# A change to a kernel

A Trainium2 kernel in raw Bass. Each change is traced through the code before it is run; then its result is given, and at the end why.

## The inputs

From the reference program:

~~~python
kernel_name = 'mk_adaln_d1_jaxref_r8_c17eb3'
~~~

The reference program's inputs, by name, type and shape:

~~~text
L0_attn_x: float32 [2, 512, 256]
L0_attn_Wq: float32 [256, 256]
L0_attn_Wk: float32 [256, 256]
L0_attn_Wv: float32 [256, 256]
L0_attn_Wo: float32 [256, 256]
L0_attn_conv_w: float32 [256, 1, 4]
L0_attn_conv_b: float32 [256]
L0_attn_Wig: float32 [256, 256]
L0_attn_big: float32 [256]
L0_attn_Wog: float32 [256, 256]
L0_attn_bog: float32 [256]
L0_attn_Wg: float32 [256, 16]
L0_attn_bg: float32 [16]
L0_attn_vnw: float32 [16]
L0_attn_vnb: float32 [16]
L0_attn_mnw: float32 [16]
L0_attn_mnb: float32 [16]
L0_attn_gnw: float32 [256]
L0_attn_gnb: float32 [256]
L0_attn_ln1w: float32 [256]
L0_attn_ln1b: float32 [256]
L0_attn_ln2w: float32 [256]
L0_attn_ln2b: float32 [256]
L0_attn_Wgate: float32 [256, 1024]
L0_attn_Wval: float32 [256, 1024]
L0_attn_Wout: float32 [1024, 256]
L0_ffn_gate_weight: float32 [16, 256]
L0_ffn_gate_up_weights: float32 [16, 352, 256]
L0_ffn_down_weights: float32 [16, 256, 176]
L0_ffn_shared_gate_up: float32 [704, 256]
L0_ffn_shared_down: float32 [256, 352]
L0_c: float32 [2, 256]
L0_wmod: float32 [256, 1536]
~~~

## The kernel

This version passes the check below. Parts that the changes do not touch are left out, as marked.

~~~python
import concourse.bass as bass
from concourse import mybir
from contextlib import ExitStack
FP32 = mybir.dt.float32
FP32R = mybir.dt.float32r
ALU = mybir.AluOpType
ACT = mybir.ActivationFunctionType
AX = mybir.AxisListType
P = 128
NB = 2
T = 512
C = 256
KC = C // P
NT = T // P
NH, HD = 16, 16
KCONV = 4
PAD = KCONV - 1
FF = 1024
NF = FF // P
NE, FE = 16, 176
NG = NE + 1
HIDDEN = NE * FE + 2 * FE
NM = -(-HIDDEN // P)
WM = 2 * KC * P + C
TOPK = 4
EPS = 1e-5
LN_HALF = -0.6931471805599453
COLS = ["ln1w", "ln1b", "cw0", "cw1", "cw2", "cw3", "cb", "big", "bg", "bog", "gnw", "gnb", "ln2w", "ln2b"]
ONCE = ["vnw", "vnb", "mnw", "mnb"]
NPAR = 2 * len(COLS) + len(ONCE)
MATS = ["q", "k", "ig", "v", "ga", "og", "o"]
LOG_SET, SILU_SET = "natural_log_exp_and_others", "silu_and_others"
LEAD = 8
NQ = NM + LEAD
SLOTS = 4
NCH_FF, NCH_OUT = 4, 2
NR = NE * FE // P
ALL = 2
GATES = 3
ORDER = [NR, NR + 1, *range(6), NR + 2, *range(6, NR)]
def tile_of(q):
    return ORDER[q % NM]
def step_of(b, i):
    return i + LEAD * b
def gated_tile(b, i):
    return tile_of(step_of(b, i)) < NR
def gate_number(b, i):
    return sum(gated_tile(b, j) for j in range(i))
def gate_pieces(t):
    edges = sorted({t * P, (t + 1) * P, *(e * FE for e in range(NE + 1) if t * P < e * FE < (t + 1) * P)})
    return [(a // FE, a - t * P, b - t * P) for a, b in zip(edges, edges[1:])]
TENSOR_PLAN = """
# ... lines 53 to 59 stand in the diff
"""
POOL_PLAN = """
    vcentre wsm.0 wsm.1 wsm.2 wsm.3 wsm.4 wsm.5 wsm.6 chunkhi.0 chunk.0 sqq.0 chunkhi.1 chunk.1 rstd.0.2 rstd.1.0 rstd.1.1 sqq.1 sqk.1 sqv.1 chunkhi.2 chunk.2 rstd.1.2 chunkhi.3 chunk.3 chunkhi.4 chunk.4 chunkhi.5 chunk.5 rstd.0.3 rstd.1.3 elow.0 elow.1 elow.2 elow.3 elow.4 elow.5 elow.6 elow.7
"""
def plan(text):
    for step in text.split():
        name, *args = step.split(".")
        yield name, [int(a) for a in args]
def adaln_block_kernel(nc, x, cT, wmod, par, wsm, wff, wout, wgate, wmoe, sel, mats, out):
    ctx = ExitStack()
    with ctx:
        def sb(name, shape, dt=FP32):
            return ctx.enter_context(nc.sbuf_tensor(name, shape, dt))
        def sem(name):
            return ctx.enter_context(nc.semaphore(name))
        mats_sb = sb("mats_sb", [P, 3, P])
        ident, blk, cen = (mats_sb[:, i, :] for i in range(3))
        par_sb = sb("par_sb", [P, NPAR])
        half = sb("half", [P, NPAR])
        wg_sb = sb("wg_sb", [P, KC, NE])
        cT_sb = sb("cT_sb", [P, KC * NB])
        cs = sb("cs", [P, KC * NB])
        cB = sb("cB", [P, KC * NB, P])
        const = sb("const", [P, 6])
        mod = sb("mod", [P, NB, 3, C])
        modc = sb("modc", [P, 2 * KC, NB])
        gbc = sb("gbc", [P, KC, NB])
        gbtmp = sb("gbtmp", [P, KC, NB])
        gtmp = sb("gtmp", [P, 2, C])
        wsm_hi = sb("wsm_hi", [P, KC, len(MATS) * C], FP32R)
        wsm_lo = sb("wsm_lo", [P, KC, len(MATS) * C], FP32R)
        wff_hi = sb("wff_hi", [P, KC, 2 * FF], FP32R)
        wff_lo = sb("wff_lo", [P, KC, 2 * FF], FP32R)
        wout_hi = sb("wout_hi", [P, NF, C], FP32R)
        wout_lo = sb("wout_lo", [P, NF, C], FP32R)
        stage = sb("stage", [P, 2, 1024])
        wT = sb("wT", [NE, NB, T])
        w_rows = nc.dram_tensor("w_rows", (NB, NE, T), FP32)
# ... lines 98 to 100 left out
        W = [[sb(f"w{b}_{i}", [P, KC, T]) for i in range(7)] for b in range(NB)]
        a_hi = [sb(f"a_hi{b}", [P, KC, T], FP32R) for b in range(NB)]
        a_lo = [sb(f"a_lo{b}", [P, KC, T], FP32R) for b in range(NB)]
        b_hi = [sb(f"b_hi{b}", [P, KC, T], FP32R) for b in range(NB)]
        b_lo = [sb(f"b_lo{b}", [P, KC, T], FP32R) for b in range(NB)]
        st = [sb(f"st{b}", [P, NT, 6]) for b in range(NB)]
        mv = [sb(f"mv{b}", [P, NT, 2]) for b in range(NB)]
        rr = [sb(f"rr{b}", [P, NT]) for b in range(NB)]
        top8 = [sb(f"top8{b}", [P, NT, 8]) for b in range(NB)]
        sc = [sb(f"sc{b}", [P, NT, NE + 4]) for b in range(NB)]
        rep = [sb(f"rep{b}", [P, NT, NE + 4]) for b in range(NB)]
        sums = [sb(f"sums{b}", [P, NT]) for b in range(NB)]
        wres = [sb(f"wres{b}", [P, NT, NE]) for b in range(NB)]
        gate_b = [sb(f"gate_b{b}", [P, GATES, T]) for b in range(NB)]
        PS = [ctx.enter_context(nc.psum_tensor(f"ps{i}", [P, 2, T], FP32)) for i in range(4)]
        PA = lambda b: PS[2 * b]
        PB = lambda b: PS[2 * b + 1]
        H1, CV = PS[2], PS[3]
        tok = lambda ps: ps[:, :, :].rearrange("p a (t c) -> p (a t) c", c=C)
        k_home = [PA(0), W[1][2]]
        v_home = [PB(0), W[1][3]]
        wmod_raw = [W[0][2 + i] for i in range(3)]
        wsm_raw = [W[1][3 + i] for i in range(4)]
        v_raw = wsm_raw[MATS.index("v") // 2][:, :, MATS.index("v") % 2 * C:(MATS.index("v") % 2 + 1) * C]
        def col(name, c=0, of=None):
            j = 2 * COLS.index(name) + c if name in COLS else 2 * len(COLS) + ONCE.index(name)
            return (par_sb if of is None else of)[:, j:j + 1]
        def mat(w, name, k, m):
            o = MATS.index(name) * C + m * P
            return w[:, k, o:o + P]
        f32 = lambda ap: ap.bitcast(FP32)
        def tiles(p):
            return range(NT) if p == ALL else range(2 * p, 2 * p + 2)
        def parts(b, p):
            return 2 * b + p + 1 if p < ALL else 2 * b + 1
        S = {}
        def s(name):
            return S[name]
        for name in (
            "cT_in par_in x_again out_done "
            "cs_ready cB_ready const_ready par_half "
# ... lines 142 to 148 stand in the diff
            "gated out_hi out_lo wo_psum wo_sb tw_psum tw_used var2 rstd2 hn2_ready t2_psum h2_full h2_hi h2_lo "
            "g_psum v2_psum silu_done prod_done hid_hi hid_lo down_done acc_sb tm_psum tm_used "
            "var3 rstd3 hn3_ready t3_psum h3_full h3_lo lg_psum lg_sub exp_done wres_ready wt_psum wt_ready "
            "dve_order act_order pool_order moe_hi moe_ready msum_psum msum_sb msum_dve mt_psum y_ready"
        ).split():
            S[name] = sem(name)
        x_in = [sem(f"x_in{i}") for i in range(NB + 1)]
        wmod_in = [sem(f"wmod_in{i}") for i in range(3)]
        for name in "sqk_ready sqv_ready".split():
            for b in range(NB):
                S[f"{name}{b}"] = sem(f"{name}{b}")
        for name in "mg_psum mu_psum msilu mprod mgated mhi mlo mdown".split():
            for b in range(NB):
                S[f"{name}{b}"] = sem(f"{name}{b}")
        stage_in = [sem(f"stage_in{i}") for i in range(2)]
        wsm_in = [sem(f"wsm_in{i}") for i in range(4)]
        raw_in = [sem(f"raw_in{i}") for i in range(2)]
        w_rows_in = [sem(f"w_rows_in{b}") for b in range(NB)]
        gate_in = [[sem(f"gate_in{b}_{g}") for g in range(GATES)] for b in range(NB)]
        CH = [("ff", i) for i in range(NCH_FF)] + [("out", i) for i in range(NCH_OUT)]
        def chunk(c):
            kind, i = CH[c]
            slot = stage[:, c % 2, :]
            if kind == "ff":
                return (slot.rearrange("p (k n) -> p k n", k=KC), wff_hi[:, :, i * 512:(i + 1) * 512],
                        wff_lo[:, :, i * 512:(i + 1) * 512])
            return (slot.rearrange("p (f n) -> p f n", n=C), wout_hi[:, 4 * i:4 * i + 4, :],
                    wout_lo[:, 4 * i:4 * i + 4, :])
        def raw_slot(j):
            return W[1][4 + j][:, :, :].rearrange("p a n -> p (a n)")[:, 0:WM]
        flat = {id(w): w[:, :, :].rearrange("p k n -> p (k n)") for w in (wsm_hi, wsm_lo)}
        def mw(w, j, o=0, n=WM):
            return flat[id(w)][:, j * WM + o:j * WM + o + n]
        def mgu(w, j, k, which):
            return mw(w, j, (2 * k + which) * P, P)
        def mdn(w, j, m):
            return mw(w, j, 2 * KC * P + m * P, P)
        block = ctx.enter_context(nc.Block())
        @block.sync
        def _(sp):
            def load_wsm(i):
                n = min(2 * C, len(MATS) * C - i * 2 * C)
                sp.dma_start(wsm_raw[i][:, :, 0:n], wsm[:, :, i * 2 * C:i * 2 * C + n]).then_inc(wsm_in[i], 16)
# ... lines 192 to 212 left out
            for n, (kind, i) in enumerate(CH):
# ... lines 214 to 216 left out
                sp.dma_start(chunk(n)[0], src).then_inc(stage_in[n % 2], 16)
            for b in range(NB):
                sp.wait_ge(s("gated"), KC * (b + 1))
# ... lines 220 to 251 left out
        def _(pool):
            n = [0]
            def link(ins):
                ins.then_inc(s("pool_order"), 1)
                n[0] += 1
                pool.wait_ge(s("pool_order"), n[0])
# ... lines 258 to 279 left out
            def square(b, dst, src, given, ready, count, raw):
# ... lines 281 to 285 left out
                for c in range(KC):
                    pool.wait_ge(s(given), count + c + 1)
                    nc.gpsimd.tensor_tensor(W[b][dst][:, c, :], W[b][src][:, c, :], W[b][src][:, c, :],
                                            ALU.mult).then_inc(s(ready), 1)
            on_pool = [args[0] for name, args in plan(POOL_PLAN) if name == "chunkhi"]
            def chunk_high(c):
                pool.wait_ge(stage_in[c % 2], 16 * (c // 2 + 1))
                raw, hi, _ = chunk(c)
                nc.gpsimd.tensor_copy(hi, raw).then_inc(s("chunk_hi_pool"), 1)
            def chunk_low(c):
                raw, hi, lo = chunk(c)
# ... lines 297 to 301 left out
            def rstd(b, i):
                pool.wait_ge(s(f"var{i}"), parts(b, ALL) if i < 2 else b + 1)
                link(nc.gpsimd.tensor_scalar(rr[b][:, :], mv[b][:, :, 1], EPS, None, ALU.add))
                nc.gpsimd.tensor_tensor(rr[b][:, :], rr[b][:, :], const[:, 5:6].broadcast_to([P, NT]),
                                        ALU.pow).then_inc(s("rstd_b1" if i < 2 else f"rstd{i}"), 1)
# ... lines 307 to 309 left out
            steps = {
                "sqq": lambda b: square(b, 4, 1, "q_used", "sqq_ready", KC * b, 4),
                "sqk": lambda b: square(b, 5, 2, "k_used", f"sqk_ready{b}", 0, 6),
                "sqv": lambda b: square(b, 6, 3, "v_used", f"sqv_ready{b}", 0, 7),
                "wsm": wsm_low, "vcentre": centre_v, "chunkhi": chunk_high, "chunk": chunk_low, "rstd": rstd, "elow": moe_low,
# ... lines 315 to 320 left out
        def _(act):
            n = [0]
            loaded = [None]
            def link(ins):
                ins.then_inc(s("act_order"), 1)
                n[0] += 1
                act.wait_ge(s("act_order"), n[0])
# ... lines 328 to 330 left out
                    loaded[0] = name
            eps, tiny, epstiny, lnhalf, one = (const[:, i:i + 1] for i in range(5))
            def rsqrt(out, in_, bias, scale=1.0, bias2=0.0):
                table(LOG_SET)
                link(nc.scalar.activation(out, in_, ACT.Ln, bias=bias, scale=scale))
                return nc.scalar.activation(out, out, ACT.Exp, scale=-0.5, bias=bias2)
            table(SILU_SET)
            act.wait_ge(s("cT_in"), 16)
            nc.scalar.activation(cs[:, :], cT_sb[:, :], ACT.Silu).then_inc(s("cs_ready"), 1)
            act.wait_ge(s("const_ready"), 1)
            table(LOG_SET)
            def to_high_and_full(b, hi, full, ps, scale, bias, ready):
                for c in range(KC):
                    nc.scalar.activation(full(c), ps[:, c, :], ACT.Identity, scale=scale(c), bias=bias(c))
                    nc.scalar.activation(hi[:, c, :], ps[:, c, :], ACT.Identity, scale=scale(c),
                                         bias=bias(c)).then_inc(s(ready), 1)
            def wsm_high(m):
                if MATS[m] == "v":
                    act.wait_ge(s("vcentred"), 1)
                else:
                    act.wait_ge(wsm_in[m // 2], 32 if m // 2 == 3 else 16)
                nc.scalar.activation(wsm_hi[:, :, m * C:(m + 1) * C],
                                     wsm_raw[m // 2][:, :, (m % 2) * C:(m % 2 + 1) * C],
                                     ACT.Copy).then_inc(s("wsm_hi_ready"), 1)
            def shift(b):
                act.wait_ge(s("mod_shift"), b + 1)
                nc.scalar.activation(mod[:, b, 1, :], PB(0)[:, 0, C:2 * C], ACT.Identity, bias=one)
                nc.scalar.activation(mod[:, b, 0, :], PB(0)[:, 0, 0:C], ACT.Copy).then_inc(s("mod_shift_sb"), 1)
            def rstd(b, i, p):
                t = tiles(p)
                act.wait_ge(s(f"var{i}"), parts(b, p))
                rsqrt(rr[b][:, t[0]:t[-1] + 1], mv[b][:, t[0]:t[-1] + 1, 1], eps).then_inc(s(f"rstd{i}"), 1)
            def h1hi(b, c):
                act.wait_ge(s("par_in"), 32)
                act.wait_ge(s("t1_psum"), 3 if b else 2)
                nc.scalar.activation(a_hi[b][:, c, :], H1[:, c, :], ACT.Identity, scale=col("ln1w", c),
                                     bias=col("ln1b", c)).then_inc(s("h1_hi"), 1)
            def h1(b, c):
# ... lines 369 to 374 stand in the diff
            def q(b):
                for m in range(KC):
                    act.wait_ge(s("q_psum"), KC * b + m + 1)
                    nc.scalar.activation(W[b][1][:, m, :], (PB(0) if b == 0 else CV)[:, m, :],
                                         ACT.Copy).then_inc(s("q_used"), 1)
            def k(b):
                for m in range(KC):
                    act.wait_ge(s("k_psum"), KC * b + m + 1)
                    nc.scalar.activation(k_home[b][:, m, :], CV[:, m, :], ACT.Copy).then_inc(s("k_used"), 1)
            def v(b):
                act.wait_ge(s("wsm_ready"), 2)
                for m in range(KC):
                    act.wait_ge(s("v_psum"), KC * b + m + 1)
                    nc.scalar.activation(v_home[b][:, m, :], CV[:, m, :], ACT.Copy).then_inc(s("v_used"), 1)
            def sqk(b):
                if b:
                    act.wait_ge(s("wsm_ready"), 6)
                for c in range(KC):
                    act.wait_ge(s("k_psum"), KC * b + c + 1)
                    nc.scalar.activation(W[b][5][:, c, :], k_home[b][:, c, :], ACT.Square).then_inc(s(f"sqk_ready{b}"), 1)
            def sqv(b):
                if b:
                    act.wait_ge(s("wsm_ready"), 7)
                for c in range(KC):
                    act.wait_ge(s("v_psum"), KC * b + c + 1)
                    nc.scalar.activation(W[b][6][:, c, :], v_home[b][:, c, :], ACT.Square).then_inc(s(f"sqv_ready{b}"), 1)
            def xconv(b):
                table(SILU_SET)
                if b:
                    act.wait_ge(s("v_used"), KC)
                else:
                    act.wait_ge(s("mod_gate_sb"), NB)
                    act.wait_ge(s("modc_ready"), 1)
                for c in range(KC):
                    act.wait_ge(s("conv_ready"), KC * b + c + 1)
                    link(nc.scalar.activation(CV[:, c, :], W[b][0][:, c, :], ACT.Silu))
                    nc.scalar.activation(b_hi[b][:, c, :], CV[:, c, :], ACT.Copy).then_inc(s("x_hi"), 1)
            def tanh_half(b, dst, ps, bias, given, ready):
                table(SILU_SET)
                for c in range(KC):
                    act.wait_ge(s(given), KC * b + c + 1)
                    nc.scalar.activation(dst[:, c, :], ps[:, c, :], ACT.Tanh, scale=0.5,
                                         bias=col(bias, c, of=half)).then_inc(s(ready), 1)
            def ig(b):
                act.wait_ge(s("par_half"), 1)
                tanh_half(b, W[b][0], H1, "big", "ig_psum", "ig_tanh")
            def ga(b):
                act.wait_ge(s("par_half"), 1)
                tanh_half(b, gm[b], CV, "bg", "ga_psum", "ga_tanh")
            def og(b):
                act.wait_ge(s("a1_done"), KC * (b + 1))
                tanh_half(b, W[b][0], CV, "bog", "og_psum", "og_tanh")
            def rk(b):
                table(LOG_SET)
                for c in range(KC):
                    act.wait_ge(s("ssk_psum"), KC * b + c + 1)
                    rsqrt(W[b][5][:, c, :], H1[:, c, :], tiny, scale=float(HD),
                          bias2=lnhalf).then_inc(s("rk_ready"), 1)
            def rv(b):
                table(LOG_SET)
                for c in range(KC):
                    act.wait_ge(s("ssv_psum"), KC * b + c + 1)
                    rsqrt(W[b][6][:, c, :], H1[:, c, :], eps).then_inc(s("rv_ready"), 1)
            def sqm(b):
# ... lines 439 to 441 left out
            def rm(b):
# ... lines 443 to 446 left out
            def sqo(b):
# ... lines 448 to 450 left out
            def ro(b):
# ... lines 452 to 455 left out
            def gated(b):
                for c in range(KC):
                    act.wait_ge(s("gated"), KC * b + c + 1)
                    nc.scalar.activation(a_hi[b][:, c, :], PA(b)[:, c, :], ACT.Copy).then_inc(s("out_hi"), 1)
            def wo(b):
# ... lines 461 to 463 left out
            def h2hi(b, c):
                act.wait_ge(s("t2_psum"), b + 1)
                nc.scalar.activation(b_hi[b][:, c, :], PB(b)[:, c, :], ACT.Identity, scale=col("ln2w", c),
                                     bias=col("ln2b", c)).then_inc(s("h2_hi"), 1)
            def h2(b, c):
                act.wait_ge(s("h2_hi"), KC * b + c + 1)
                nc.scalar.activation(PB(b)[:, c, :], PB(b)[:, c, :], ACT.Identity, scale=col("ln2w", c),
                                     bias=col("ln2b", c)).then_inc(s("h2_full"), 1)
            def silu(b, f):
# ... lines 473 to 476 left out
            def hid(b, f):
# ... lines 478 to 481 left out
                nc.scalar.activation(a_hi[b][:, f % 2, :], W[b][2][:, f % 2, :], ACT.Copy).then_inc(s("hid_hi"), 1)
            def acc(b):
                act.wait_ge(s("h2_lo"), KC * (b + 1))
                act.wait_ge(s("down_done"), (b + 1) * NF)
                for c in range(KC):
                    nc.scalar.activation(W[b][3][:, c, :], PB(b)[:, c, :], ACT.Copy).then_inc(s("acc_sb"), 1)
            def h3(b):
                act.wait_ge(s("modc_ready"), 1)
                act.wait_ge(s("t3_psum"), b + 1)
                to_high_and_full(b, b_hi[b], lambda c: W[b][3][:, c, :], PB(b),
                                 lambda c: modc[:, KC + c, b:b + 1], lambda c: modc[:, c, b:b + 1], "h3_full")
            def exp(b):
                table(LOG_SET)
                act.wait_ge(s("lg_sub"), b + 1)
                nc.scalar.activation(rep[b][:, :, 0:NE], rep[b][:, :, 0:NE], ACT.Exp).then_inc(s("exp_done"), 1)
            def chunk_high(c):
                act.wait_ge(stage_in[c % 2], 16 * (c // 2 + 1))
                raw, hi, _ = chunk(c)
                nc.scalar.activation(hi, raw, ACT.Copy).then_inc(s("chunk_hi"), 1)
            def moe_high(q):
                if q == 0:
                    act.wait_ge(s("wo_psum"), KC * NB)
                act.wait_ge(raw_in[q % 2], 16 * (q // 2 + 1))
                if 0 <= q - SLOTS < NM - 1:
                    act.wait_ge(s("mdown0"), q - SLOTS + 1)
                if q - SLOTS == NM - 1:
                    act.wait_ge(s("msum_psum"), KC)
                if q - SLOTS >= LEAD:
                    act.wait_ge(s("mdown1"), q - SLOTS - LEAD + 1)
                nc.scalar.activation(mw(wsm_hi, q % SLOTS), raw_slot(q % 2), ACT.Copy).then_inc(s("moe_hi"), 1)
            def moe_silu(b, i):
                table(SILU_SET)
                act.wait_ge(s(f"mg_psum{b}"), i + 1)
                nc.scalar.activation(W[b][1][:, i % 2, :], PS[2 * b + 1][:, 0, :], ACT.Silu).then_inc(s(f"msilu{b}"), 1)
            def moe_hid(b, i):
                act.wait_ge(s(f"mgated{b}"), i + 1)
                if i >= 2:
                    act.wait_ge(s(f"mdown{b}"), i - 1)
                nc.scalar.activation(a_hi[b][:, i % 2, :], W[b][3][:, i % 2, :], ACT.Copy).then_inc(s(f"mhi{b}"), 1)
            def moe(b, i):
# ... lines 522 to 528 stand in the diff
                "h3": h3, "exp": exp, "ehigh": lambda b, q: moe_high(q), "esilu": moe_silu, "ehid": moe_hid,
            }
            for name, args in plan(SCALAR_PLAN):
                steps[name](*args)
            def sum_out(b):
                act.wait_ge(s("gbc_ready"), 1)
                act.wait_ge(s("msum_psum"), KC * b + 1)
                nc.scalar.activation(W[b][0][:, 0, :], PS[2 * b][:, 0, :], ACT.Copy,
                                     scale=gbc[:, 0, b:b + 1]).then_inc(s("msum_sb"), 1)
            for q in range(LEAD, NQ):
                if q < NM:
                    moe(0, q)
                if q + 2 < NQ:
                    moe_high(q + 2)
                moe(1, q - LEAD)
                if q == NM:
                    sum_out(0)
            sum_out(1)
        @block.vector
        def _(dve):
            n = [0]
            def done(ins):
                ins.then_inc(s("dve_order"), 1)
                n[0] += 1
                return n[0]
            def link(ins):
                dve.wait_ge(s("dve_order"), done(ins))
            def stats(b, rows, ready, p=ALL):
                for t in tiles(p):
                    at = done(nc.vector.bn_stats(st[b][:, t, :], rows[:, t, :]))
                dve.wait_ge(s("dve_order"), at)
                for t in tiles(p):
                    last = nc.vector.bn_aggr(mv[b][:, t, :], st[b][:, t, :])
                last.then_inc(s(ready), 1)
            def normalise(b, dst, rows, p=ALL):
                for t in tiles(p):
                    last = nc.vector.tensor_scalar(dst[:, t, :], rows[:, t, :], mv[b][:, t, 0:1], rr[b][:, t:t + 1],
                                                   ALU.subtract, ALU.mult)
                return last
# ... lines 568 to 572 left out
            def minus_high(lo, full, hi, c, given, b, ready):
                dve.wait_ge(s(given), KC * b + c + 1)
                nc.vector.tensor_tensor(lo[:, c, :], full, f32(hi[:, c, :]), ALU.subtract).then_inc(s(ready), 1)
# ... lines 576 to 579 left out
            def scaled0(b, p):
# ... lines 581 to 585 left out
                for t in tiles(p):
                    at["scaled", b, p] = done(nc.vector.scalar_tensor_tensor(
                        tok(W[b][1])[:, t, :], tok(W[b][0])[:, t, :], mv[b][:, t, 0:1], mod[:, b, 1, :] if b else PA(0)[:, 0, 0:C],
                        ALU.subtract, ALU.mult))
            def shifted(b, p):
                dve.wait_ge(s("rstd_b1" if b else "rstd0"), 1 if b else p + 1)
                if b == 0:
                    dve.wait_ge(s("mod_shift"), 1)
                dve.wait_ge(s("dve_order"), at["scaled", b, p])
                for t in tiles(p):
                    at["shifted", b, p] = done(nc.vector.scalar_tensor_tensor(
                        hm[b][:, t, :], tok(W[b][1])[:, t, :], rr[b][:, t:t + 1], mod[:, b, 0, :] if b else PA(0)[:, 1, 0:C],
                        ALU.mult, ALU.add))
            def var1(b, p):
                dve.wait_ge(s("dve_order"), at["shifted", b, p])
                stats(b, hm[b], "var1", p)
            def hn1(b, p):
                dve.wait_ge(s("rstd_b1" if b else "rstd1"), 2 if b else p + 1)
                normalise(b, tok(W[b][1]), hm[b], p).then_inc(s("hn_ready"), 1)
            def vsum():
                dve.wait_ge(wsm_in[MATS.index("v") // 2], 16)
                vw = v_raw.rearrange("p k (h d) -> p k h d", d=HD)
                link(nc.vector.tensor_reduce(vmean[:, :].rearrange("p (k h) -> p k h", k=KC), vw, AX.X, ALU.add))
                nc.vector.tensor_scalar(vmean[:, :], vmean[:, :], 1.0 / HD, None, ALU.mult).then_inc(s("vsum_ready"), 1)
            def scaled():
                dve.wait_ge(s("par_in"), 32)
                nc.vector.tensor_scalar(half[:, :], par_sb[:, :], 0.5, None, ALU.mult).then_inc(s("par_half"), 1)
            def modc_():
                dve.wait_ge(s("mod_chan"), 3)
                part = CV[:, 0, 0:3 * KC * NB].rearrange("p (j b) -> p j b", b=NB)
                nc.vector.tensor_copy(modc[:, 0:KC, :], part[:, 0:KC, :])
                at["gbc"] = done(nc.vector.tensor_copy(gbc[:, :, :], part[:, 2 * KC:3 * KC, :]))
                nc.vector.tensor_scalar(modc[:, KC:2 * KC, :], part[:, KC:2 * KC, :], 1.0, None,
                                        ALU.add).then_inc(s("modc_ready"), 1)
            def signed_floor(g, sign):
                link(nc.vector.tensor_scalar(sign, g, 0.0, 2.0, ALU.is_ge, ALU.mult))
                link(nc.vector.tensor_scalar(sign, sign, -1.0, None, ALU.add))
                link(nc.vector.tensor_tensor(g, g, sign, ALU.mult))
                return nc.vector.scalar_tensor_tensor(g, g, 0.25, sign, ALU.max, ALU.mult)
            def gbc_():
                dve.wait_ge(s("dve_order"), at["gbc"])
                signed_floor(gbc[:, :, :], gbtmp[:, :, :]).then_inc(s("gbc_ready"), 1)
            def h1lo(b, c):
# ... lines 629 to 636 stand in the diff
                                                         ALU.mult, ALU.add)
                    if k:
                        link(ins)
                    else:
                        ins.then_inc(s("conv_ready"), 1)
            def xlo(b, c):
                minus_high(b_lo[b], CV[:, c, :], b_hi[b], c, "x_hi", b, "x_lo")
            def a1(b):
                for c in range(KC):
                    dve.wait_ge(s(f"sqk_ready{b}"), c + 1)
                    dve.wait_ge(s("ig_tanh"), KC * b + c + 1)
                    nc.vector.scalar_tensor_tensor(k_home[b][:, c, :], W[b][0][:, c, :], 1.0, k_home[b][:, c, :],
                                                   ALU.add, ALU.mult).then_inc(s("a1_done"), 1)
            def gamma(b):
                dve.wait_ge(s("ga_tanh"), KC * (b + 1))
                nc.vector.tensor_scalar(gm[b][:, :, :], gm[b][:, :, :], 0.5, 0.5,
                                        ALU.mult, ALU.add).then_inc(s("gamma_ready"), 1)
            def modg(b):
                dve.wait_ge(s("mod_gate_sb"), b + 1)
                at["modg", b] = done(signed_floor(mod[:, b, 2, :], gtmp[:, b, :]))
            def uk(b):
                if b == 0:
                    dve.wait_ge(s("mod_shift"), NB)
                for c in range(KC):
                    dve.wait_ge(s("a1_done"), KC * b + c + 1)
                    dve.wait_ge(s("rk_ready"), KC * b + c + 1)
                    at["uk", b, c] = done(nc.vector.tensor_tensor(W[b][2][:, c, :], k_home[b][:, c, :], W[b][5][:, c, :],
                                                                  ALU.mult))
            def uv(b):
                if b == 0:
                    dve.wait_ge(s("mod_gate"), NB)
                    dve.wait_ge(s("mod_chan"), 3)
                for c in range(KC):
                    dve.wait_ge(s("rv_ready"), KC * b + c + 1)
                    at["uv", b, c] = done(nc.vector.scalar_tensor_tensor(
                        v_home[b][:, c, :], v_home[b][:, c, :], col("vnw"), W[b][6][:, c, :], ALU.mult, ALU.mult))
                for c in range(KC):
                    dve.wait_ge(s("dve_order"), at["uv", b, c])
                    dve.wait_ge(s("dve_order"), at["uk", b, c])
                    nc.vector.scalar_tensor_tensor(W[b][3][:, c, :], v_home[b][:, c, :], col("vnb"), W[b][2][:, c, :],
                                                   ALU.add, ALU.mult).then_inc(s("u_ready"), 1)
            def mem(b):
                dve.wait_ge(s("gamma_ready"), b + 1)
                for c in range(KC):
# ... lines 681 to 683 left out
                    nc.vector.tensor_tensor_scan(PB(b)[:, c, :], gm[b][:, c, :], PA(b)[:, c, :], 0.0,
                                                 ALU.mult, ALU.add).then_inc(s("mem_ready"), 1)
            def o1(b):
                at = [0] * KC
                for c in range(KC):
                    dve.wait_ge(s("rm_ready"), KC * b + c + 1)
                    at[c] = done(nc.vector.scalar_tensor_tensor(PB(b)[:, c, :], PB(b)[:, c, :], col("mnw"),
                                                                W[b][5][:, c, :], ALU.mult, ALU.mult))
                    dve.wait_ge(s("dve_order"), at[c])
                    nc.vector.scalar_tensor_tensor(W[b][3][:, c, :], PB(b)[:, c, :], col("mnb"), W[b][1][:, c, :],
                                                   ALU.add, ALU.mult).then_inc(s("o1_ready"), 1)
            def osig(b):
                dve.wait_ge(s("og_tanh"), KC * (b + 1))
                done(nc.vector.tensor_scalar(W[b][0][:, :, :], W[b][0][:, :, :], 0.5, 0.5, ALU.mult, ALU.add))
            def gated(b):
                at = [0] * KC
                for c in range(KC):
                    dve.wait_ge(s("ro_ready"), KC * b + c + 1)
                    at[c] = done(nc.vector.scalar_tensor_tensor(PA(b)[:, c, :], PA(b)[:, c, :], col("gnw", c),
                                                                W[b][6][:, c, :], ALU.mult, ALU.mult))
                    dve.wait_ge(s("dve_order"), at[c])
                    nc.vector.scalar_tensor_tensor(PA(b)[:, c, :], PA(b)[:, c, :], col("gnb", c),
                                                   W[b][0][:, c, :], ALU.add, ALU.mult).then_inc(s("gated"), 1)
            def sqe(b):
                for c in range(KC):
                    dve.wait_ge(s("sqq_ready"), KC * b + c + 1)
                    dve.wait_ge(s("sqo_ready"), KC * b + c + 1)
                    nc.vector.scalar_tensor_tensor(W[b][6][:, c, :], W[b][4][:, c, :], EPS * HD, W[b][6][:, c, :],
                                                   ALU.mult, ALU.add).then_inc(s("sqe_ready"), 1)
            def outlo(b):
                for c in range(KC):
                    minus_high(a_lo[b], PA(b)[:, c, :], a_hi[b], c, "out_hi", b, "out_lo")
            def wo(b):
                dve.wait_ge(s("tw_psum"), b + 1)
                nc.vector.tensor_tensor(hm[b][:, :, :], hm[b][:, :, :], tok(PA(b)), ALU.add).then_inc(s("tw_used"), 1)
# ... lines 719 to 724 left out
            def h2lo(b):
                for c in range(KC):
                    minus_high(b_lo[b], PB(b)[:, c, :], b_hi[b], c, "h2_full", b, "h2_lo")
            def prod(b, f):
# ... lines 729 to 731 left out
                nc.vector.tensor_tensor(W[b][2][:, f % 2, :], W[b][1][:, f % 2, :], PA(b)[:, 1, :],
                                        ALU.mult).then_inc(s("prod_done"), 1)
            def hidlo(b, f):
                i = b * NF + f
                dve.wait_ge(s("hid_hi"), i + 1)
                nc.vector.tensor_tensor(a_lo[b][:, f % 2, :], W[b][2][:, f % 2, :], f32(a_hi[b][:, f % 2, :]),
                                        ALU.subtract).then_inc(s("hid_lo"), 1)
            def sum3(b):
                dve.wait_ge(s("tm_psum"), b + 1)
                nc.vector.tensor_tensor(hm[b][:, :, :], hm[b][:, :, :], tok(PA(b)), ALU.add).then_inc(s("tm_used"), 1)
            def gated3(b):
                dve.wait_ge(s("tm_used"), b + 1)
                dve.wait_ge(s("dve_order"), at["modg", b])
                at["gated3", b] = done(nc.vector.tensor_tensor(hm[b][:, :, :], hm[b][:, :, :], per_token(b, 2),
                                                               ALU.mult))
            def plus_x(b):
                dve.wait_ge(s("x_again"), 16 * (b + 1))
                dve.wait_ge(s("dve_order"), at["gated3", b])
                at["x", b] = done(nc.vector.tensor_tensor(hm[b][:, :, :], hm[b][:, :, :], tok(W[b][0]), ALU.add))
# ... lines 751 to 756 left out
            def h3lo(b):
                for c in range(KC):
                    minus_high(b_lo[b], W[b][3][:, c, :], b_hi[b], c, "h3_full", b, "h3_lo")
# ... lines 760 to 767 left out
            def topk(b):
                dve.wait_ge(s("exp_done"), b + 1)
                link(nc.vector.tensor_reduce(sums[b][:, :], rep[b][:, :, 0:NE], AX.X, ALU.add))
                link(nc.vector.reciprocal(sums[b][:, :], sums[b][:, :]))
                link(nc.vector.tensor_tensor(sc[b][:, :, 0:NE], rep[b][:, :, 0:NE],
                                             sums[b][:, :].unsqueeze(2).broadcast_to([P, NT, NE]), ALU.mult))
# ... lines 774 to 776 left out
                link(nc.vector.tensor_copy(top8[b][:, :, TOPK:8], sc[b][:, :, NE:NE + 4]))
# ... lines 778 to 780 left out
                nc.vector.scalar_tensor_tensor(wres[b][:, :, :], rep[b][:, :, 0:NE], 0.0, sc[b][:, :, 0:NE],
                                               ALU.is_lt, ALU.mult).then_inc(s("wres_ready"), 1)
# ... lines 783 to 785 left out
            def moe_gated(b, i):
# ... lines 787 to 789 left out
                if gated_tile(b, i):
# ... lines 791 to 795 left out
                    nc.vector.tensor_tensor(first[:, j, :], W[b][1][:, j, :], gate_b[b][:, n % GATES, :],
                                            ALU.mult).then_inc(s(f"mprod{b}"), 1)
                    dve.wait_ge(s(f"mprod{b}"), n + 1)
                dve.wait_ge(s(f"mu_psum{b}"), i + 1)
                nc.vector.tensor_tensor(W[b][3][:, j, :], first[:, j, :], up_bank, ALU.mult).then_inc(s(f"mgated{b}"), 1)
            def moe_lo(b, i):
                j = i % 2
                dve.wait_ge(s(f"mhi{b}"), i + 1)
                nc.vector.tensor_tensor(a_lo[b][:, j, :], W[b][3][:, j, :], f32(a_hi[b][:, j, :]),
# ... lines 805 to 808 left out
            steps = {
                "var0": var0, "scaled0": scaled0, "shifted": shifted, "var1": var1, "hn1": hn1, "vsum": vsum, "scaled": scaled, "modc": modc_, "gbc": gbc_,
                "h1lo": h1lo, "conv": conv, "xlo": xlo, "a1": a1, "gamma": gamma, "modg": modg, "uk": uk, "uv": uv, "mem": mem,
                "o1": o1, "osig": osig, "sqe": sqe, "gated": gated, "outlo": outlo, "wo": wo, "var2": var2, "hn2": hn2, "h2lo": h2lo,
# ... lines 813 to 817 left out
            def sum_out(b):
                dve.wait_ge(s("gbc_ready"), 1)
                dve.wait_ge(s("msum_psum"), KC * b + 2)
                nc.vector.tensor_scalar(W[b][0][:, 1, :], PS[2 * b][:, 1, :], gbc[:, 1, b:b + 1], None,
                                        ALU.mult).then_inc(s("msum_dve"), 1)
            def finish(b):
                for t in range(NT):
                    dve.wait_ge(s("mt_psum"), NT // 2 * b + t // 2 + 1)
                    nc.vector.tensor_tensor(hm[b][:, t, :], hm[b][:, t, :], tok(PS[2 * b + 1])[:, t, :],
                                            ALU.add).then_inc(s("y_ready"), 1)
# ... lines 828 to 838 left out
        def _(pe):
# ... lines 840 to 903 left out
            def scale():
# ... lines 905 to 910 left out
            def shift(b):
# ... lines 912 to 920 left out
            def t1(b, p):
# ... lines 922 to 925 left out
                to_channels(H1, tok(W[b][1]), p).then_inc(s("t1_psum"), 1)
            def gate(b):
# ... lines 928 to 941 left out
            def q(b):
# ... lines 943 to 946 left out
                small_high("q", b, CV if b else PB(0), a_hi[b], "h1_hi")
            def qlo(b):
                small_low("q", b, CV if b else PB(0), a_lo[b], "h1_lo", "q_psum")
            def k(b):
                if b:
                    pe.wait_ge(s("q_used"), KC * (b + 1))
                else:
                    pe.wait_ge(s("var1"), parts(0, 1))
                small_high("k", b, CV if b else PA(0), a_hi[b], "h1_hi")
            def klo(b):
                small_low("k", b, CV if b else PA(0), a_lo[b], "h1_lo", "k_psum")
            def v(b):
                if b:
                    pe.wait_ge(s("k_used"), KC * b)
                else:
                    pe.wait_ge(s("q_used"), KC)
                small("v", b, CV if b else PB(0), a_hi[b], a_lo[b], "h1_hi", "h1_lo", "v_psum")
            def ig(b):
                pe.wait_ge(s("conv_ready"), KC * (b + 1))
                pe.wait_ge(s("h1_lo"), KC * (b + 1))
                small_high("ig", b, H1, b_hi[b], "x_hi")
            def iglo(b):
                small_low("ig", b, H1, b_lo[b], "x_lo", "ig_psum")
            def ga(b):
                pe.wait_ge(s("x_lo"), KC * (b + 1))
                small("ga", b, CV, b_hi[b], b_lo[b], "x_hi", "x_lo", "ga_psum")
            def ssk(b):
                for c in range(KC):
                    pe.wait_ge(s("ig_tanh"), KC * b + c + 1)
                    pe.wait_ge(s(f"sqk_ready{b}"), c + 1)
                    mm(H1[:, c, :], blk, W[b][5][:, c, :], start=True, stop=True).then_inc(s("ssk_psum"), 1)
            def og(b):
                pe.wait_ge(s("ga_tanh"), KC * (b + 1))
                small("og", b, CV, b_hi[b], b_lo[b], "x_hi", "x_lo", "og_psum")
            def ssv(b):
                for c in range(KC):
                    pe.wait_ge(s("rk_ready"), KC * b + c + 1)
                    pe.wait_ge(s(f"sqv_ready{b}"), c + 1)
                    mm(H1[:, c, :], blk, W[b][6][:, c, :], start=True, stop=True).then_inc(s("ssv_psum"), 1)
# ... lines 986 to 1004 left out
            def wo(b):
                pe.wait_ge(s("ro_ready"), KC * (b + 1))
                small("o", b, PB(b), a_hi[b], a_lo[b], "out_hi", "out_lo", "wo_psum", by_k=True)
# ... lines 1008 to 1014 left out
            def ff_down(b, f):
                i = b * NF + f
                pe.wait_ge(s("chunk_split"), NCH_FF + 1 + f // 4)
                product(lambda m: PB(b)[:, m, :], lambda k, m: wout_hi[:, f, m * P:(m + 1) * P],
                        lambda k, m: wout_lo[:, f, m * P:(m + 1) * P],
                        [a_hi[b][:, f % 2, :]], [a_lo[b][:, f % 2, :]],
# ... lines 1021 to 1086 left out
            def moe_down(b, i):
                slot, j = step_of(b, i) % SLOTS, i % 2
                pe.wait_ge(s(f"mhi{b}"), i + 1)
                if i == NM - 1:
                    for m in range(KC):
                        mm(PS[2 * b][:, m, :], mdn(wsm_hi, slot, m), a_hi[b][:, j, :], start=False, stop=False)
                        mm(PS[2 * b][:, m, :], mdn(wsm_lo, slot, m), a_hi[b][:, j, :], start=False, stop=False)
                    pe.wait_ge(s(f"mlo{b}"), i + 1)
                    for m in range(KC):
                        mm(PS[2 * b][:, m, :], mdn(wsm_hi, slot, m), a_lo[b][:, j, :], start=False,
                           stop=True).then_inc(s("msum_psum"), 1)
                    return
                for m in range(KC):
                    mm(PS[2 * b][:, m, :], mdn(wsm_hi, slot, m), a_hi[b][:, j, :], start=i == 0, stop=False)
                    mm(PS[2 * b][:, m, :], mdn(wsm_lo, slot, m), a_hi[b][:, j, :], start=False, stop=False)
                pe.wait_ge(s(f"mlo{b}"), i + 1)
                for m in range(KC):
                    last = mm(PS[2 * b][:, m, :], mdn(wsm_hi, slot, m), a_lo[b][:, j, :], start=False, stop=False)
                last.then_inc(s(f"mdown{b}"), 1)
            steps = {
                "warm": warm, "ones": ones, "scale": scale, "shift": shift, "t1": t1, "gate": gate, "chan": chan, "q": q, "qlo": qlo, "k": k, "klo": klo, "v": v,
                "ig": ig, "iglo": iglo, "ga": ga, "ssk": ssk, "og": og, "ssv": ssv, "u": u, "mem": mem, "oc": oc, "vo": vo, "wo": wo, "tw": tw, "t2": t2,
# ... lines 1109 to 1137 left out
def kernel(**inputs):
# ... lines 1139 to 1145 left out
    per_channel = {
        "ln1w": a["attn_ln1w"], "ln1b": a["attn_ln1b"], "cb": a["attn_conv_b"], "big": a["attn_big"],
        "bg": np.repeat(a["attn_bg"], HD), "bog": a["attn_bog"], "gnw": a["attn_gnw"], "gnb": a["attn_gnb"],
        "ln2w": a["attn_ln2w"], "ln2b": a["attn_ln2b"],
        **{f"cw{k}": a["attn_conv_w"][:, 0, k] for k in range(KCONV)},
# ... lines 1151 to 1153 left out
    wsm = rows(np.concatenate([a["attn_Wq"], a["attn_Wk"], a["attn_Wig"], a["attn_Wv"],
# ... lines 1155 to 1160 left out
    gate = np.concatenate([gu[:, :FE].reshape(-1, C), sg[:2 * FE], np.zeros((fill, C), f)])
# ... lines 1162 to 1164 left out
    g = np.stack([gate, up]).reshape(2, NM, P, KC, P).transpose(1, 4, 3, 0, 2).reshape(NM, P, 2 * KC * P)
# ... lines 1166 to 1171 left out
    arrays = {
        "x": a["attn_x"].reshape(NB * T, C),
        "cT": a["c"].T.reshape(KC, P, NB).transpose(1, 0, 2).reshape(P, KC * NB),
        "wmod": rows(a["wmod"]), "par": par, "wsm": wsm, "wff": wff, "wout": wout,
# ... lines 1176 to 1184 left out
~~~

## The check

Each version is built for the chip and then run in the instruction-level simulator with its race detector on. The run must end, and the outputs must be finite and agree with the reference within bounds. A version can fail by a data race, a semaphore race, a deadlock, NaN or inf, wrong values, a read of memory that it has not written, or a refusal by the build. The simulator fills memory that was never written with NaN and refuses most reads of bytes that still belong to an earlier tile.

## Change 1, to the kernel above

~~~diff
--- before.py
+++ after.py
@@ -53,7 +53,7 @@
     warm.2 ones scale shift.0 shift.1 t1.0.0 t1.0.1 k.0 klo.0 q.0 qlo.0 gate.0 gate.1 chan.0 chan.1 chan.2 v.0 ig.0 iglo.0 ga.0 ssk.0 og.0 ssv.0 u.0 mem.0 oc.0 vo.0 wo.0 tw.0 t2.0 t1.1.2 q.1 qlo.1 k.1 klo.1 v.1 ig.1 iglo.1 ga.1 ssk.1 og.1 ssv.1 u.1 mem.1 oc.1 vo.1 wo.1 tw.1 t2.1 up.0.0 down.0.0 up.0.1 down.0.1 up.0.2 down.0.2 up.0.3 down.0.3 up.0.4 down.0.4 up.0.5 down.0.5 up.0.6 down.0.6 up.0.7 down.0.7 tm.0 t3.0 logits.0 wt.0 up.1.0 down.1.0 up.1.1 down.1.1 up.1.2 down.1.2 up.1.3 down.1.3 up.1.4 down.1.4 up.1.5 down.1.5 up.1.6 down.1.6 up.1.7 down.1.7 tm.1 t3.1 logits.1 wt.1 eup.0.0 edown.0.0 eup.0.1 edown.0.1 eup.0.2 edown.0.2 eup.0.3 edown.0.3 eup.0.4 edown.0.4 eup.0.5 edown.0.5 eup.0.6 edown.0.6 eup.0.7
 """
 SCALAR_PLAN = """
-     rstd.0.0.0 rstd.0.0.1 shift.1 rstd.0.1.0 rstd.0.1.1 h1hi.0.0 h1hi.0.1 h1.0.0 h1.0.1 wsm.0 wsm.1 wsm.2 wsm.3 wsm.4 wsm.5 wsm.6  sqk.0 q.0 gate.0 gate.1 sqv.0 xconv.0 ig.0 ga.0 rk.0 og.0 rv.0 sqm.0 rm.0 sqo.0 ro.0 gated.0 wo.0  h2hi.0.0 h2hi.0.1 h2.0.0 h2.0.1 h1hi.1.0 h1hi.1.1 h1.1.0 h1.1.1 q.1 k.1 v.1 xconv.1 ig.1 ga.1 rk.1 og.1 rv.1 sqm.1 rm.1 sqo.1 ro.1 gated.1 wo.1  h2hi.1.0 h2hi.1.1 h2.1.0 h2.1.1    silu.0.0 hid.0.0 silu.0.1 hid.0.1 silu.0.2 hid.0.2 silu.0.3 hid.0.3 silu.0.4 hid.0.4 silu.0.5 hid.0.5 silu.0.6 hid.0.6 silu.0.7 hid.0.7 acc.0 h3.0 exp.0 silu.1.0 hid.1.0 silu.1.1 hid.1.1 silu.1.2 hid.1.2 silu.1.3 hid.1.3 silu.1.4 hid.1.4 silu.1.5 hid.1.5 silu.1.6 hid.1.6 silu.1.7 hid.1.7 acc.1 h3.1 exp.1 ehigh.0.0 ehigh.0.1 ehigh.0.2 esilu.0.0 ehid.0.0 ehigh.0.3 esilu.0.1 ehid.0.1 ehigh.0.4 esilu.0.2 ehid.0.2 ehigh.0.5 esilu.0.3 ehid.0.3 ehigh.0.6 esilu.0.4 ehid.0.4 ehigh.0.7 esilu.0.5 ehid.0.5 ehigh.0.8 esilu.0.6 ehid.0.6 ehigh.0.9 esilu.0.7 ehid.0.7
+     rstd.0.0.0 rstd.0.0.1 shift.1 rstd.0.1.0 rstd.0.1.1 h1hi.0.0 h1hi.0.1 h1.0.0 ct.0.0 h1.0.1 ct.0.1 wsm.0 wsm.1 wsm.2 wsm.3 wsm.4 wsm.5 wsm.6  sqk.0 q.0 gate.0 gate.1 sqv.0 xconv.0 ig.0 ga.0 rk.0 og.0 rv.0 sqm.0 rm.0 sqo.0 ro.0 gated.0 wo.0  h2hi.0.0 h2hi.0.1 h2.0.0 h2.0.1 h1hi.1.0 h1hi.1.1 h1.1.0 ct.1.0 h1.1.1 ct.1.1 q.1 k.1 v.1 xconv.1 ig.1 ga.1 rk.1 og.1 rv.1 sqm.1 rm.1 sqo.1 ro.1 gated.1 wo.1  h2hi.1.0 h2hi.1.1 h2.1.0 h2.1.1    silu.0.0 hid.0.0 silu.0.1 hid.0.1 silu.0.2 hid.0.2 silu.0.3 hid.0.3 silu.0.4 hid.0.4 silu.0.5 hid.0.5 silu.0.6 hid.0.6 silu.0.7 hid.0.7 acc.0 h3.0 exp.0 silu.1.0 hid.1.0 silu.1.1 hid.1.1 silu.1.2 hid.1.2 silu.1.3 hid.1.3 silu.1.4 hid.1.4 silu.1.5 hid.1.5 silu.1.6 hid.1.6 silu.1.7 hid.1.7 acc.1 h3.1 exp.1 ehigh.0.0 ehigh.0.1 ehigh.0.2 esilu.0.0 ehid.0.0 ehigh.0.3 esilu.0.1 ehid.0.1 ehigh.0.4 esilu.0.2 ehid.0.2 ehigh.0.5 esilu.0.3 ehid.0.3 ehigh.0.6 esilu.0.4 ehid.0.4 ehigh.0.7 esilu.0.5 ehid.0.5 ehigh.0.8 esilu.0.6 ehid.0.6 ehigh.0.9 esilu.0.7 ehid.0.7
 """
 VECTOR_PLAN = """
     var0.0.0 var0.0.1 scaled0.0.0 scaled0.0.1 shifted.0.0 shifted.0.1 var1.0.0 var1.0.1 hn1.0.0 hn1.0.1 scaled vsum conv.0.0 h1lo.0.0 h1lo.0.1 conv.0.1 modc xlo.0.0 xlo.0.1 a1.0 gamma.0 uk.0 uv.0 mem.0 o1.0 osig.0 sqe.0 gated.0 outlo.0 wo.0 var2.0 hn2.0 h2lo.0 var0.1.2 scaled0.1.2 shifted.1.2 var1.1.2 hn1.1.2 conv.1.0 h1lo.1.0 h1lo.1.1 conv.1.1 xlo.1.0 xlo.1.1 a1.1 gamma.1 uk.1 uv.1 mem.1 o1.1 osig.1 sqe.1 gated.1 outlo.1 wo.1 var2.1 hn2.1 h2lo.1 gbc modg.0 modg.1 prod.0.0 hidlo.0.0 prod.0.1 hidlo.0.1 prod.0.2 hidlo.0.2 prod.0.3 hidlo.0.3 prod.0.4 hidlo.0.4 prod.0.5 hidlo.0.5 prod.0.6 hidlo.0.6 prod.0.7 hidlo.0.7 sum3.0 gated3.0 plus_x.0 var3.0 hn3.0 h3lo.0 lgsub.0 topk.0 wt.0 prod.1.0 hidlo.1.0 prod.1.1 hidlo.1.1 prod.1.2 hidlo.1.2 prod.1.3 hidlo.1.3 prod.1.4 hidlo.1.4 prod.1.5 hidlo.1.5 prod.1.6 hidlo.1.6 prod.1.7 hidlo.1.7 sum3.1 gated3.1 plus_x.1 var3.1 hn3.1 h3lo.1 lgsub.1 topk.1 wt.1 egated.0.0 elo.0.0 egated.0.1 elo.0.1 egated.0.2 elo.0.2 egated.0.3 elo.0.3 egated.0.4 elo.0.4 egated.0.5 elo.0.5 egated.0.6 elo.0.6 egated.0.7 elo.0.7
@@ -142,7 +142,7 @@
             "mod_scale mod_shift mod_shift_sb mod_gate mod_gate_sb mod_chan modc_ready gbc_ready "
             "wsm_hi_ready vsum_ready vcentred wsm_ready chunk_hi chunk_hi_pool chunk_split "
             "var0 var1 rstd0 rstd1 rstd_b1 hn_ready t1_psum h1_hi h1_full h1_lo "
-            "q_psum q_used sqq_ready k_psum k_used v_psum v_used conv_ready x_hi x_lo "
+            "q_psum q_used sqq_ready k_psum k_used v_psum v_used conv_ready conv_first x_hi x_lo "
             "ig_psum ig_tanh ga_psum ga_tanh og_psum og_tanh a1_done gamma_ready "
             "ssk_psum rk_ready ssv_psum rv_ready u_ready uc_psum mem_ready "
             "sqm_ready ssm_psum rm_ready o1_ready oc_psum sqo_ready sqe_ready vo_psum ro_ready "
@@ -369,6 +369,10 @@
                 act.wait_ge(s("h1_hi"), KC * b + c + 1)
                 nc.scalar.activation(H1[:, c, :], H1[:, c, :], ACT.Identity, scale=col("ln1w", c),
                                      bias=col("ln1b", c)).then_inc(s("h1_full"), 1)
+            def first_tap(b, c):
+                act.wait_ge(s("h1_full"), KC * b + c + 1)
+                nc.scalar.activation(W[b][0][:, c, :], H1[:, c, :], ACT.Identity, scale=col(f"cw{PAD}", c),
+                                     bias=col("cb", c)).then_inc(s("conv_first"), 1)
             def gate(b):
                 act.wait_ge(s("mod_gate"), b + 1)
                 nc.scalar.activation(mod[:, b, 2, :], CV[:, b, 0:C], ACT.Copy).then_inc(s("mod_gate_sb"), 1)
@@ -522,7 +526,7 @@
                 moe_silu(b, i)
                 moe_hid(b, i)
             steps = {
-                "wsm": wsm_high, "chunk": chunk_high, "shift": shift, "h1": h1, "h1hi": h1hi, "h2hi": h2hi, "gate": gate, "q": q, "k": k,
+                "wsm": wsm_high, "chunk": chunk_high, "shift": shift, "h1": h1, "ct": first_tap, "h1hi": h1hi, "h2hi": h2hi, "gate": gate, "q": q, "k": k,
                 "xconv": xconv, "v": v, "ig": ig, "ga": ga, "og": og, "rk": rk, "rv": rv, "sqm": sqm, "rm": rm,
                 "rstd": rstd, "sqk": sqk, "sqv": sqv,
                 "sqo": sqo, "ro": ro, "gated": gated, "wo": wo, "h2": h2, "silu": silu, "hid": hid, "acc": acc,
@@ -629,8 +633,7 @@
                 minus_high(a_lo[b], H1[:, c, :], a_hi[b], c, "h1_full", b, "h1_lo")
             def conv(b, c):
                 acc_ = W[b][0][:, c, :]
-                dve.wait_ge(s("h1_full"), KC * b + c + 1)
-                link(nc.vector.tensor_scalar(acc_, H1[:, c, :], col(f"cw{PAD}", c), col("cb", c), ALU.mult, ALU.add))
+                dve.wait_ge(s("conv_first"), KC * b + c + 1)
                 for k in range(PAD - 1, -1, -1):
                     j = PAD - k
                     ins = nc.vector.scalar_tensor_tensor(acc_[:, j:T], H1[:, c, 0:T - j], col(f"cw{k}", c), acc_[:, j:T],
~~~

### Trace

1. The diff, hunk by hunk.
- `SCALAR_PLAN`: `ct.b.c` is inserted right after `h1.b.c`, four times (b, c in 0..1).
- Semaphore list: one new name, `conv_first`.
- New ScalarE function `first_tap`: reads `H1[:, c, :]` (PSUM `PS[2]`, one 2 KiB bank per c), writes `W[b][0][:, c, :]`, increments `conv_first`.
- ScalarE `steps`: `"ct": first_tap`.
- VectorE `conv`: the wait on `h1_full` and the linked `tensor_scalar` go; a wait on `conv_first` comes in.

2. Arithmetic and legality. The old tap was `H1 * cw3 + cb`, from `ALU.mult, ALU.add` with `col(f"cw{PAD}", c), col("cb", c)`. The new one is `ACT.Identity` with `scale=col("cw3", c)` and `bias=col("cb", c)`, the same product and sum. `COLS` holds both names. ScalarE may read PSUM and write SBUF, and `h1` already passes per-partition columns as scale and bias to Identity. All T = 512 columns are written, so the later slices `acc_[:, j:T]` find initialised bytes. `par_sb` is covered by `act.wait_ge(s("par_in"), 32)` in `h1hi`, earlier on the same queue. Values agree.

3. Counts of `conv_first`. ScalarE issues ct.0.0, ct.0.1, ct.1.0, ct.1.1, giving 1, 2, 3, 4. VectorE waits for `KC * b + c + 1`: conv.0.0 for 1, conv.0.1 for 2, conv.1.0 for 3, conv.1.1 for 4. All increments come from one engine, and the Trainium skill calls the ScalarE queue strict FIFO. No other increment can fill the count.

4. Can the new wait deadlock? ct.0.0 needs `h1_full` 1, which h1.0.0 supplies just before it. h1.0.0 needs `h1_hi` 1, which needs `t1_psum` 2, which comes from hn1 on VectorE, ahead of conv.0.0 in `VECTOR_PLAN`. ct.0.1 needs `h1_full` 2 from h1.0.1, its neighbour. Nothing that ScalarE does up to ct.0.1 waits for conv. For b = 1, `t1_psum` 3 comes from hn1.1.2, again before conv.1.0. It closes.

5. Does ScalarE overwrite `W[b][0]` while its old contents are wanted? `scaled0` reads `tok(W[b][0])`. `shifted` waits for `at["scaled", b, p]` on `dve_order`, then var1 and hn1 follow with `hn_ready`, then the transpose and `t1_psum`, then h1hi waits. For b = 0 the wait is 2, both halves; for b = 1 it is 3. So the reads are complete before ct writes. Later users, such as the `ig` tanh into `W[b][0]`, come after `x_hi` and `conv_ready`, which lie behind conv and hence behind ct.

6. On VectorE, did the removed `link` carry another wait? It ordered the first tap before tap k = 2. That now rests on `dve.wait_ge(s("conv_first"), KC * b + c + 1)`, which is on completion of ct. Taps k = 2 and 1 keep their links; k = 0 increments `conv_ready`. The positions kept in `at[...]` are values returned by `done`, so one fewer increment per conv renumbers them consistently. The old `h1_full` wait is implied, as ct itself waits for it.

7. Same-engine read after write: h1.0.0 writes `H1[:, 0, :]` and ct.0.0 reads it, with `act.wait_ge(s("h1_full"), 1)` between. It closes for every c and b.

8. Who else touches the H1 banks while ct reads? Bank c = 0 first. VectorE's order is `conv.0.0 h1lo.0.0 h1lo.0.1 conv.0.1`. conv.0.0 waits for `conv_first` 1, so its taps and h1lo.0.0, queued behind that wait, follow ct.0.0. ScalarE meanwhile runs h1.0.1 on bank c = 1. No overlap in bank c = 0.

9. Bank c = 1. ScalarE: h1.0.1 increments `h1_full` to 2, then ct.0.1 waits for 2 and reads `H1[:, 1, :]`. VectorE: h1lo.0.1 calls `minus_high(a_lo[b], H1[:, c, :], a_hi[b], c, "h1_full", b, "h1_lo")`, which waits for `h1_full` 2 and also reads `H1[:, 1, :]`. Is there an edge between ct.0.1 and h1lo.0.1? The only wait on `conv_first` before h1lo.0.1 is conv.0.0's, for 1. The wait for 2 is in conv.0.1, after h1lo.0.1. In the other direction, ct.0.1 waits for no `h1_lo`. Both are released by the same increment and nothing orders them.

10. Is this pair of reads harmful? The Trainium skill's PSUM page says two engines on one bank and quadrant at once raise `PSUM_COLLISION`, ScalarE read with VectorE read included, with wrong data for the readers. Both accesses cover all 128 partitions, hence all four quadrants, and the whole 2 KiB bank. Old code had no such pair: after h1 the only readers of H1 before PE's `ig` were conv and h1lo, both on VectorE.

11. Can timing part them? After `conv_first` 1, VectorE has three taps and h1lo.0.0 to run before h1lo.0.1, while ScalarE has h1.0.1 and ct.0.1. Usually ct.0.1 ends first, by duration alone. That is no ordering, so a detector that works on waits sees the pair; one that looks only at overlap in time, or ignores two reads, would not.

12. b = 1 repeats it: ct.1.1 and h1lo.1.1 both hang on `h1_full` 4, and VectorE has waited only for `conv_first` 3. PE's next write to H1, in `ig`, waits for `conv_ready` and `h1_lo` of both c, so it follows ct and h1lo alike.

13. Weighing. Values, counts, initialisation, and progress hold. The fault left is the unordered pair ct.b.1 and h1lo.b.1 on one PSUM bank by two engines. It is met first at b = 0. The forecast is a reported bank conflict, with a remaining chance of a pass if two reads apart in simulated time are let through.

Verdict before the run: it fails with a data race (chance of passing: 30 in 100).

### Result

The version failed with a data race.

~~~text
PsumBankConflict: PSUM bank conflict (core 0): DVE READ(ps2) and the earlier Activation READ(ps2) both use PSUM bank 5, partitions 0-31, and nothing orders them: the earlier instruction is Activation instruction #17 and engine DVE is only synchronized with Activation instructions through #16.
Prior Instruction I-489 : ACT Activation wait:S[h1_full]>=2 out=[dt.float32@w0_0_set+512:[[1024, 128], [1, 512]]] in=[dt.float32@ps2_set+512:[[1024, 128], [1, 512]], dt.float32@par_sb_set+13:[[32, 128], [1, 1]], dt.float32@par_sb_set+11:[[32, 128], [1, 1]], 0] func=ActivationFunctionType.Identity  update:S[conv_first]++1
Current Instruction I-1254 : DVE TensorTensor wait:S[h1_full]>=2 out=[dt.float32r@a_lo0_set+512:[[1024, 128], [1, 512]]] in=[dt.float32@ps2_set+512:[[1024, 128], [1, 512]], dt.float32@a_hi0_set+512:[[1024, 128], [1, 512]]] op=AluOpType.subtract  update:S[h1_lo]++1
~~~

## Trying a fix

Step 9 found this pair. Activation #17, `I-489`, is ct.0.1 on `ps2` bank 5; `I-1254` is h1lo.0.1, released by the same `h1_full` 2. DVE is synchronized only through #16. Each `h1lo` must wait for its own `conv_first` count, which also mends b = 1.

~~~diff
--- before.py
+++ after.py
@@ -631,5 +631,5 @@
                 signed_floor(gbc[:, :, :], gbtmp[:, :, :]).then_inc(s("gbc_ready"), 1)
             def h1lo(b, c):
-                minus_high(a_lo[b], H1[:, c, :], a_hi[b], c, "h1_full", b, "h1_lo")
+                minus_high(a_lo[b], H1[:, c, :], a_hi[b], c, "conv_first", b, "h1_lo")
             def conv(b, c):
                 acc_ = W[b][0][:, c, :]
~~~

`minus_high` waits for `KC * b + c + 1`, the count that ct.b.c supplies, so its PSUM read completes before h1lo starts. `first_tap` itself waits for `h1_full`, so the full and high values remain ordered. No count changes. ScalarE reaches each ct without needing the `h1_lo` counts of the same b, so no cycle is expected. The remaining risk is a conflict in left-out lines that the first report hid, which weighs little. Chance of passing: 93 in 100.

The patched version passed the check.

The run confirms that the patched version passes, both values of b included; it was not run on a chip. The patch cures the fault: each `h1lo` now starts after its own first tap has completed. It gives up the overlap of `h1lo.b.1` with `ct.b.1`; `h1lo.b.0` already stood behind conv.b.0's wait. Moving `h1lo.b.1` behind `conv.b.1` in `VECTOR_PLAN` would put it behind that step's wait on `conv_first`; this other repair was not run.

## Why change 1 failed

The deciding rule is in the message and in the Trainium skill's PSUM page: two engines on one bank and quadrant must be ordered, reads against reads included. A chip has no arbitration there; if the two reads overlap, it raises the collision error and readers mostly get wrong data. Before the change the first tap ran on VectorE, in one queue with `h1lo`. ScalarE's own reads of the bank, in `h1hi` and `h1`, were complete before the `h1_full` count that released both, so no second engine read the bank beside them.

The trace in hindsight. The forecast was right. Steps 9 and 10 decided it, and both hold: step 9 found the pair that nothing orders, and step 10 supplied the read-against-read rule. The result settles the doubt left in steps 11 and 13: the checker works on ordering and counts two reads. Step 11's view that ct.0.1 usually ends first is a guess about durations, not run, and it decided nothing. Step 12's repeat at b = 1 was not reached by the failing run; the patched version orders that pair too, and its run passed.

To carry over. When a read of a PSUM bank moves to another engine, check that waits order it, in one direction or the other, with every access by a different engine to the same bank and quadrant, because on trn2 even two reads there at the same time collide. A wait that stands behind an access in its engine's queue does not hold that access back.
